# A change to a kernel

A Trainium2 kernel in raw Bass. Each change is traced through the code before it is run; then its result is given, and at the end why.

## The inputs

From the reference program:

~~~python
kernel_name = 'mk_conv_seq_d2_conv_nhwc384_r4_8acd6d'
~~~

The reference program's inputs, by name, type and shape:

~~~text
x: float32 [16, 16, 16, 96]
L0_conv_n1_g: float32 [96]
L0_conv_n1_b: float32 [96]
L0_conv_w_in: float32 [96, 192]
L0_conv_b_in: float32 [192]
L0_conv_k_conv: float32 [3, 3, 1, 192]
L0_conv_on_g: float32 [192]
L0_conv_on_b: float32 [192]
L0_conv_w_out: float32 [192, 96]
L0_conv_b_out: float32 [96]
L0_conv_n2_g: float32 [96]
L0_conv_n2_b: float32 [96]
L0_conv_w1: float32 [96, 384]
L0_conv_b1: float32 [384]
L0_conv_w2: float32 [384, 96]
L0_conv_b2: float32 [96]
L1_conv_norm1_scale: float32 [96]
L1_conv_norm1_bias: float32 [96]
L1_conv_Wu: float32 [96, 96]
L1_conv_bu: float32 [96]
L1_conv_Wg: float32 [96, 96]
L1_conv_bg: float32 [96]
L1_conv_A: float32 [96, 96]
L1_conv_norm2_scale: float32 [96]
L1_conv_norm2_bias: float32 [96]
L1_conv_mlp_w1: float32 [96, 384]
L1_conv_mlp_b1: float32 [384]
L1_conv_mlp_w2: float32 [384, 96]
L1_conv_mlp_b2: float32 [96]
~~~

## The kernel

This version passes the check below. Parts that the changes do not touch are left out, as marked.

~~~python
from contextlib import ExitStack
import concourse.bass as bass
from concourse import mybir
F32 = mybir.dt.float32
F32R = mybir.dt.float32r
ALU = mybir.AluOpType
ACT = mybir.ActivationFunctionType
IMAGES, SIDE, D = 16, 16, 96
INNER, HIDDEN, STEPS = 2 * D, 4 * D, 8
DECAY, GAIN = 0.6, 0.4
P = 128
TOKENS = SIDE * SIDE
TILES = IMAGES // 2
TILE = 2 * TOKENS
CHUNKS = TILE // P
HB = INNER - P
HJ = HIDDEN // P
ROW = SIDE + 2
IMG = (SIDE + 1) * ROW
BANK = 512
AT_A = BANK - IMG
AT_B = ROW + 2
TAPS = [(dy, dx) for dy in (-1, 0, 1) for dx in (-1, 0, 1)]
# ... lines 24 to 26 left out
T_BANK = 0
V_BANK = 6
# ... lines 29 to 31 left out
WO_COPIES = 5
L1_COPIES = 8
L1_HIGH = 4
COLS = (["n1_g", "n1_b", "b_inA", "b_inB"] + [f"kA{t}" for t in range(9)] + [f"kB{t}" for t in range(9)]
        + ["on_gA", "on_gB", "on_bA", "on_bB", "n2_g", "n2_b", "b1_0", "b1_1", "b1_2",
# ... lines 37 to 43 stand in the diff
def peeled(i, k):
    return isinstance(i, int) and i == k
def is_last(t):
    return peeled(t, TILES - 1)
def wait(engine, sem, count):
    if not isinstance(count, int) or count > 0:
        engine.wait_ge(sem, count)
def build(nc, x, cols_d, rows_d, w0_d, w1_d, mix_d, ident_d, out):
    x_d = x.rearrange("(t i p) f -> t p i f", i=2, p=P)
    out_d = out.rearrange("(t i p) f -> t p i f", i=2, p=P)
    with ExitStack() as ctx:
        def sb(name, cols, dt=F32, rows=P):
            return ctx.enter_context(nc.sbuf_tensor(name, [rows, cols], dt))
# ... lines 57 to 60 left out
        bank = {b: ctx.enter_context(nc.psum_tensor(f"bank{b}", [P, 512], F32)) for b in (0, 1, 4, 5)}
        bank[2], bank[3] = pA[:, 0:BANK], pA[:, BANK:2 * BANK]
        bank[6], bank[7] = pM[:, 0:BANK], pM[:, BANK:2 * BANK]
        pB = bank[1]
        cols = sb("cols", len(COLS))
        rows = sb("rows", 3 * D)
        w0 = sb("w0", 1248)
        w1 = sb("w1", 960)
        mix = sb("mix", 2 * TOKENS)
# ... lines 70 to 75 stand in the diff
            ("wi_h", 384), ("w1_h", 384), ("m1_h", 384), ("ug_h", 2 * D)))
        wi_l, w1_l, m1_l, ug_l = (sb(n, c, F32R) for n, c in (
            ("wi_l", 384), ("w1_l", 384), ("m1_l", 384), ("ug_l", 2 * D)))
        woA_f, woB_f = sb("woA_f", D), sb("woB_f", D)
        woA, woBB = sb("woA", D), sb("woBB", 2 * D)
        woB0, woB1 = woBB[:, 0:D], woBB[:, D:2 * D]
        a_half, lhs_ug, lhs_m1 = sb("a_half", D), sb("lhs_ug", D), sb("lhs_m1", D)
        bias = sb("bias", 16)
        brow, brow_p, wo_mean = sb("brow", D), sb("brow_p", D), sb("wo_mean", D)
        B = {n: bias[:, k:k + 1] for k, n in enumerate(
            ["b1_0", "b1_1", "b1_2", "m1_0", "m1_1", "m1_2", "u", "g", "u_neg_half", "g_half"])}
        def col(name, n=P):
            k = COLS.index(name)
            return cols[0:n, k:k + 1]
        x_all = sb("x_all", TILES * CHUNKS * D)
        st1, var1, rs1 = sb("st1", 12), sb("var1", 4), sb("rs1", 4)
# ... lines 92 to 100 left out
        cA = [sb(f"cA{k}", (2 * SIDE + 1) * SIDE) for k in range(2)]
        cB = [sb(f"cB{k}", TOKENS) for k in range(2)]
        local = sb("local", 2 * 2 * INNER)
        mixed = sb("mixed", 2 * 2 * INNER)
        mcA, mcB = sb("mcA", TILE), sb("mcB", TOKENS)
        xb, x2 = sb("xb", CHUNKS * D), sb("x2", CHUNKS * D)
        hid = sb("hid", HJ * TILE)
# ... lines 108 to 110 left out
        x4, x4b, y = sb("x4", CHUNKS * D), sb("x4b", CHUNKS * D), sb("y", CHUNKS * D)
        hid1 = sb("hid1", HJ * TILE)
        s = {n: sem(n) for n in (
# ... lines 114 to 120 stand in the diff
            "bn2_step", "var2_ready", "ln2_step", "xn2_ready", "x2b_ready", "tr2_done", "x2_split", "x2_lo",
            "hid_psum", "gelu_done", "w2_done", "x3_ready",
            "bn3_step", "var3_ready", "ln3_step", "xn3_ready", "tr3_done", "x3_split", "x3_lo", "gu_psum",
# ... lines 124 to 129 left out
        def half(h):
            return slice(h * TOKENS, (h + 1) * TOKENS)
        def rec(k, h):
            return bank[REC_BANK[2 * h + k % 2]][0:D, 0:TOKENS]
        def run(engine, body0, body1, turn, head=lambda i: None):
            for i in range(-2, 3):
                body0(i)
            for i in range(3, TILES - 2):
                body0(i)
            for i in range(TILES - 2, TILES + 1):
# ... lines 140 to 144 left out
            for i in range(3, TILES - 2):
                body1(i)
            for i in range(TILES - 2, TILES + 2):
                body1(i)
        def ln2_bank(t):
            return bank[1 if t >= TILES - 2 else 0]
        def w_out_bank(t):
            return bank[1 if t >= TILES - 1 else 0]
# ... lines 153 to 159 left out
            return v[0:D, :].rearrange("c (i p a) -> c i a p", i=2, a=2)
        def scan_psum():
# ... lines 162 to 167 stand in the diff
            shifted = (p_home(c)[:, atA:atA + (2 * SIDE + 1) * ROW], pB[:, atB:atB + SIDE * ROW])
            return [(acc[c % 2][:, :].rearrange("c (r w) -> c r w", w=SIDE),
                     src.rearrange("c (r w) -> c r w", w=ROW)[:, :, 0:SIDE])
                    for acc, src in zip((cA, cB), shifted)]
        def image(p, at):
            return p[:, at:at + SIDE * ROW].rearrange("c (r w) -> c r w", w=ROW)[:, :, 0:SIDE]
        @block.sync
        def _(sp):
# ... lines 176 to 186 left out
            sp.dma_start(w1[:, :], w1_d).then_inc(s["w1_loaded"], 16)
            for t in range(3, TILES):
                load_x(t)
            for t in range(TILES):
                sp.wait_ge(s["y_ready"], t + 1)
                sp.dma_start(out_d[t], y[:, :].rearrange("p (i f) -> p i f", i=2)).then_inc(s["y_stored"], 16)
            sp.wait_ge(s["y_stored"], 16 * TILES)
        @block.gpsimd
        def _(pool):
            pool.memset(ones[:, :], 1.0).then_inc(s["ones_set"], 1)
# ... lines 197 to 202 left out
            ones_row = ones[D:D + 1, :].unsqueeze(1).broadcast_to([1, CHUNKS, P])
            for k, (row, op) in enumerate(((xh1, ALU.mult), (xl1, ALU.subtract))):
# ... lines 205 to 210 left out
            def inverse_std(rs, var, step):
                pool.tensor_tensor(rs[:, :], var[:, :], power[:, :], ALU.pow).then_inc(step, 1)
            def minus_mean(ng, st, step):
                pool.tensor_tensor(ng[:, :], st[:, 1:12:3], minus[:, :], ALU.mult).then_inc(step, 1)
            def normalize(xn, v, ng, rs, ready):
                for k in range(CHUNKS):
                    pool.tensor_scalar(xn[:, k * D:(k + 1) * D], v[:, k * D:(k + 1) * D], ng[:, k:k + 1],
                                       rs[:, k:k + 1], ALU.add, ALU.mult).then_inc(ready, 1)
            def add_row(res, v, row, ready):
# ... lines 220 to 225 stand in the diff
                for lhs, name in ((lhs_ug, "s3"), (lhs_m1, "s4")):
                    pool.tensor_scalar(lhs[0:D, :], ident[0:D, 0:D], -1.0 / D, col(name, D), ALU.add, ALU.mult)\
                        .then_inc(s["lhs1_ready"], 1)
# ... lines 229 to 232 left out
            def setup_w_out():
                pool.wait_ge(s["wo_copied"], WO_COPIES)
                pool.wait_ge(s["rows_loaded"], 16)
                pool.tensor_tensor(brow[:, :], brow_p[:, :], rows[:, 0:D], ALU.add).then_inc(s["brow_ready"], 1)
                pool.wait_ge(s["onb_ready"], 4)
                for k, (res, v, lo, hi) in enumerate(((woA, woA_f, 0, P), (woB0, woB_f, 0, HB),
                                                      (woB1, woB_f, HB, P))):
                    wait(pool, s["wo_ready"], k)
                    pool.tensor_tensor(res[lo:hi, :], v[lo:hi, :], wo_mean[lo:hi, :], ALU.add)\
                        .then_inc(s["wo_ready"], 1)
                pool.wait_ge(s["wo_ready"], 3)
            def setup2():
                for count, low, v, high in ((3, ug_l, ug_f, ug_h), (4, m1_l, m1_f, m1_h)):
                    pool.wait_ge(s["prep_high"], count)
                    pool.tensor_tensor(low[0:D, :], v[0:D, :], high[0:D, :].bitcast(F32), ALU.subtract)\
# ... lines 248 to 253 stand in the diff
                    split_low(xl1, xc1, xh1).then_inc(s["x1_lo"], 1)
                if tile_known(g):
                    pool.wait_ge(s["x2_split"], 2 * g + 2)
                    wait(pool, s["hid_psum"], 3 * g)
# ... lines 258 to 267 stand in the diff
                    pool.wait_ge(s["varm_ready"], m + 1)
# ... lines 269 to 275 stand in the diff
                    inverse_std(rs2, var2, s["ln2_step"])
                    wait(pool, s["tr2_done"], m)
# ... lines 278 to 280 left out
                if tile_known(c):
                    pool.wait_ge(s["x_loaded"], 16 * c + 16)
                    if peeled(i, 0):
                        setup_w_out()
# ... lines 285 to 287 left out
            def ln3_std(n):
                if tile_known(n):
                    pool.wait_ge(s["var3_ready"], n + 1)
                    wait(pool, s["xn3_ready"], 4 * n)
                    inverse_std(rs3, var3, s["ln3_step"])
# ... lines 293 to 298 left out
            def head(i):
                if i == TILES - 2:
                    ln3_std(0)
                if i == TILES - 1:
                    ln3_std(1)
            def turn():
                body0(TILES + 1)
# ... lines 306 to 308 left out
            def body1(i):
                n, c, m = i + 2, i, i - 1
                if tile_known(m):
                    pool.wait_ge(s["var4_ready"], m + 1)
                    wait(pool, s["xn4_ready"], 4 * m)
                    inverse_std(rs4, var4, s["ln4_step"])
# ... lines 315 to 322 left out
        def _(act):
            act.dma_start(cols[:, :], cols_d).then_inc(s["cols_loaded"], 16)
            act.dma_start(ident[:, :], ident_d).then_inc(s["ident_loaded"], 16)
            act.dma_start(rows[:, :], rows_d.broadcast_to([P, 3 * D])).then_inc(s["rows_loaded"], 16)
            def split_high(xc, xh, src, done):
                act.activation(xc, src, ACT.Copy).then_inc(done, 1)
                act.activation(xh, src, ACT.Copy).then_inc(done, 1)
            def w0s(name, n=P):
                return w0[0:n, W0[name][0]:W0[name][1]]
            def setup_on():
                act.wait_ge(s["cols_loaded"], 16)
                act.wait_ge(s["ones_set"], 1)
                for res, name in ((onbA, "on_bA"), (onbB, "on_bB")):
                    act.activation(res[:, :], ones[:, :], ACT.Copy, scale=col(name)).then_inc(s["onb_ready"], 1)
                act.wait_ge(s["w0_loaded"], 16)
                for res, w, name in ((woA_f, "w_outA", "on_gA"), (woB_f, "w_outB", "on_gB")):
                    act.activation(res[:, :], w0s(w), ACT.Copy, scale=col(name)).then_inc(s["onb_ready"], 1)
            def setup_w1():
                act.wait_ge(s["w0_rest_loaded"], 16)
                act.activation(w1_f[0:D, :], w0s("w1", D), ACT.Copy, scale=col("n2_g", D)).then_inc(s["w1_high"], 1)
                act.wait_ge(s["w1_high"], 1)
# ... lines 344 to 354 stand in the diff
                act.activation(a_half[0:D, :], w1[0:D, W1["A"][0]:W1["A"][1]], ACT.Copy, scale=0.5)\
# ... lines 356 to 370 stand in the diff
                    act.activation(B[name][0:D], B[source][0:D], ACT.Copy, scale=scale)\
                       .then_inc(s["prep_high"], 1)
                act.activation(ug_h[0:D, :], ug_f[0:D, :], ACT.Copy).then_inc(s["prep_high"], 1)
                act.activation(m1_h[0:D, :], m1_f[0:D, :], ACT.Copy).then_inc(s["prep_high"], 1)
            def gelu0(g, banks, parts=range(HJ)):
                if 0 in parts:
                    wait(act, s["w2_done"], g)
                for j in parts:
                    act.wait_ge(s["hid_psum"], 3 * g + j + 1)
                    act.activation(hid[:, j * TILE:(j + 1) * TILE], bank[banks[j]][:, :], ACT.Gelu,
                                   bias=B[f"b1_{j}"]).then_inc(s["gelu_done"], 1)
            def split3(f):
                if tile_known(f):
# ... lines 384 to 386 left out
                    act.activation(xh3[0:D, :], bank[T_BANK][0:D, :], ACT.Copy).then_inc(s["x3_split"], 1)
            def normalize1(n):
                if not tile_known(n):
                    return
                act.wait_ge(s["ln1_step"], n + 1)
                act.wait_ge(s["x_loaded"], 16 * n + 16)
                wait(act, s["trx_done"], n)
                xt = x_tile(n)
                for k in range(CHUNKS):
                    act.activation(xn1[:, k * D:(k + 1) * D], xt[:, k * D:(k + 1) * D], ACT.Copy,
                                   scale=rs1[:, k:k + 1]).then_inc(s["xn1_ready"], 1)
            def first_taps(f, groups=(0, 1)):
                if not tile_known(f):
                    return
# ... lines 401 to 406 stand in the diff
            def body0(i):
                n, f, m, g = i + 2, i + 1, i - 1, i - 2
                if tile_known(m):
                    for k in range(2):
                        if k == 0:
                            act.wait_ge(s["cT_done"], 2 * m + 2)
                            wait(act, s["mix_done"], 2 * m)
                        act.activation(local[:, k * 384:(k + 1) * 384], bank[4 + k][:, 0:384],
# ... lines 415 to 421 stand in the diff
                    if peeled(f, 0):
# ... lines 423 to 428 stand in the diff
                    wait(act, s["hid_psum"], 3 * g)
                    split_high(xc2[0:D, :], xh2[0:D, :], ln2_bank(g)[0:D, :], s["x2_split"])
                if tile_known(m):
                    wait(act, s["mtr_done"], m)
                    wait(act, s["varm_ready"], m)
                    for a in range(2):
# ... lines 435 to 440 stand in the diff
                    act.activation(mcA[:, :], bank[4][:, :], ACT.Copy).then_inc(s["mc_ready"], 1)
                    act.activation(mcB[:, :], bank[5][:, 0:TOKENS], ACT.Copy).then_inc(s["mc_ready"], 1)
# ... lines 443 to 470 stand in the diff
            def evac_gu(c):
                if tile_known(c):
# ... lines 473 to 475 left out
                    act.activation(th[c % 2][0:D, :], bank[g_bank][0:D, :], ACT.Tanh, bias=B["g_half"][0:D],
                                   scale=0.5).then_inc(s["gu_ready"], 1)
                    act.wait_ge(s["gu_psum"], 2 * c + 2)
                    act.activation(nu[c % 2][0:D, :], bank[u_bank][0:D, :], ACT.Identity,
                                   bias=B["u_neg_half"][0:D], scale=-0.5).then_inc(s["gu_ready"], 1)
            def scale_rows(xn, v, rs, ready):
                for k in range(CHUNKS):
                    act.activation(xn[:, k * D:(k + 1) * D], v[:, k * D:(k + 1) * D], ACT.Copy,
                                   scale=rs[:, k:k + 1]).then_inc(ready, 1)
# ... lines 485 to 496 left out
            def turn():
                body0(TILES + 1)
                split3(1)
                gelu0(TILES - 1, M1_BANK)
                act.preload_act_table(ACT.Gelu_apprx_tanh)
            def body1(i):
                f, c, m, g = i + 1, i, i - 1, i - 2
                def gelu(j):
                    if tile_known(g):
# ... lines 506 to 508 left out
                        act.activation(hid1[:, j * TILE:(j + 1) * TILE], bank[M1_BANK[j]][:, :],
                                       ACT.Gelu_apprx_tanh, bias=B[f"m1_{j}"]).then_inc(s["gelu1_done"], 1)
# ... lines 511 to 517 left out
                if tile_known(m):
# ... lines 519 to 521 left out
                    act.activation(xh4[0:D, :], bank[T_BANK][0:D, :], ACT.Copy).then_inc(s["x4_split"], 1)
# ... lines 523 to 525 left out
        def _(dve):
            def pairs(v):
                return [v[:, 2 * a * D:2 * (a + 1) * D].rearrange("p (j c) -> p c j", j=2) for a in range(2)]
            def stats(st, var, sources, width, eps, step, ready, t, between=lambda a: None):
# ... lines 530 to 534 left out
                dve.tensor_scalar(var[:, :], st[:, 2:12:3], 1.0 / width, eps, ALU.mult, ALU.add).then_inc(ready, 1)
            def setup_p():
                for p in (bank[2], bank[3], pB, bank[6], bank[7]):
                    dve.memset(p[:, :], 0.0).then_inc(s["p_zero"], 1)
            def setup_lhs():
                dve.wait_ge(s["cols_loaded"], 16)
                dve.wait_ge(s["ident_loaded"], 16)
                dve.tensor_scalar(lhs_w[0:D, 0:D], ident[0:D, 0:D], -1.0 / D, col("n1_g", D),
                                  ALU.add, ALU.mult).then_inc(s["lhs_ready"], 1)
                dve.tensor_copy(lhs_w[0:D, D:D + 1], col("n1_b", D)).then_inc(s["lhs_ready"], 1)
                dve.wait_ge(s["pads_zero"], 2)
                dve.tensor_copy(lhs_bA[:, D:D + 1], col("b_inA")).then_inc(s["lhs_ready"], 1)
                dve.tensor_copy(lhs_bB[:, D:D + 1], col("b_inB")).then_inc(s["lhs_ready"], 1)
            def setup_w_in():
                dve.wait_ge(s["lhs_psum"], 1)
                dve.tensor_copy(wi_h[0:D + 1, :], bank[5][0:D + 1, 0:384]).then_inc(s["wi_ready"], 1)
                dve.wait_ge(s["wi_ready"], 1)
                dve.tensor_tensor(wi_l[0:D + 1, :], bank[5][0:D + 1, 0:384],
                                  wi_h[0:D + 1, :].bitcast(F32), ALU.subtract).then_inc(s["wi_ready"], 1)
                dve.wait_ge(s["x1_split"], 2)
# ... lines 555 to 576 left out
            def head(i):
                if i == TILES - 2:
                    ln3_stats(0)
                if i == TILES - 1:
                    ln3_stats(1)
            def body0(i):
                n, c, m, e = i + 2, i, i - 1, i - 3
                def tap(k, groups=(0, 1)):
# ... lines 585 to 595 stand in the diff
                    setup_p()
                if peeled(i, -1):
                    setup_lhs()
                    setup_w_in()
                def ln1_stats(between=lambda grp: None):
                    dve.wait_ge(s["x_loaded"], 16 * n + 16)
                    wait(dve, s["ln1_step"], n)
                    stats(st1, var1, pairs(x_tile(n)), D, EPS0, s["bn1_step"], s["var1_ready"], n, between)
                if tile_known(n) and not peeled(i, 0):
                    ln1_stats(lambda grp: tap(1, [grp]))
# ... lines 606 to 611 left out
                if peeled(i, TILES):
# ... lines 613 to 617 left out
                def mixed_stats(a):
                    if tile_known(m):
# ... lines 620 to 622 left out
                        dve.bn_stats(stm[:, 6 * a:6 * a + 6],
                                     mixed[:, a * 2 * INNER:(a + 1) * 2 * INNER].rearrange("p (j c) -> p c j", j=2))\
# ... lines 625 to 629 left out
                if tile_known(m):
                    dve.wait_ge(s["bnm_step"], 2 * m + 2)
                    dve.tensor_scalar(varm[:, :], stm[:, 2:12:3], 1.0 / INNER, EPS0, ALU.mult, ALU.add)\
# ... lines 633 to 635 left out
                if peeled(i, TILES):
                    first_h(0)
                if tile_known(m):
# ... lines 639 to 643 left out
                    for k in range(CHUNKS):
                        at = 2 * (k % 2) + k // 2
                        dve.scalar_tensor_tensor(out=x2[:, k * D:(k + 1) * D], in0=w_out_bank(m)[:, k * D:(k + 1) * D],
                                                 scalar=rsm[:, at:at + 1], in1=xb[:, k * D:(k + 1) * D],
                                                 op0=ALU.mult, op1=ALU.add).then_inc(s["x2_ready"], 1)
# ... lines 649 to 651 left out
            def step(c, k, halves=(0, 1)):
                if tile_known(c):
                    if k in (0, 2) and 0 in halves:
                        wait(dve, s["hs_step"], 2 * c - 1 + k // 2)
                    for h in halves:
                        dve.wait_ge(s["step_done"], HALF_STEPS * c + 2 * k + h + 1)
                        dve.scalar_tensor_tensor(out=moved(c, k + 1)[0:D, half(h)], in0=th[c % 2][0:D, half(h)],
                                                 scalar=1.0, in1=step_bank(k, h), op0=ALU.add, op1=ALU.mult)\
                           .then_inc(s["q_ready"], 1)
            def first_h(c):
                dve.wait_ge(s["gu_ready"], 2 * c + 2)
                wait(dve, s["h8_ready"], 2 * (c - 1))
                dve.scalar_tensor_tensor(out=hs[c % 2][0:D, :], in0=th[c % 2][0:D, :], scalar=-1.0,
                                         in1=nu[c % 2][0:D, :], op0=ALU.add, op1=ALU.mult).then_inc(s["q_ready"], 1)
# ... lines 666 to 672 left out
            def turn():
# ... lines 674 to 682 left out
                residual3(TILES - 1, bank[T_BANK])
# ... lines 684 to 719 left out
        def _(pe):
            def wc0(name, lo=0, hi=None, n=P):
                a, b = W0[name]
                return w0[0:n, a + lo:b if hi is None else a + hi]
            def wc1(name, lo=0, hi=None, n=P):
                a, b = W1[name]
                return w1[0:n, a + lo:b if hi is None else a + hi]
            def setup_w_in():
                pe.wait_ge(s["w_in_loaded"], 16)
                pe.wait_ge(s["lhs_ready"], 4)
                pe.matmul(bank[5][0:D + 1, 0:384], lhs_w[0:D, :], wc0("w_in", n=D), start=True, stop=True)
                pe.matmul(bank[5][0:D + 1, 0:P], lhs_bA[:, :], ident[:, :], start=False, stop=True,
                          skip_group_check=True)
                pe.matmul(bank[5][0:D + 1, P:P + HB], lhs_bB[0:HB, :], ident[0:HB, 0:HB], start=False, stop=True,
                          skip_group_check=True)
                pe.matmul(bank[5][0:D + 1, 3 * P - HB:3 * P], lhs_bB[0:HB, :], ident[0:HB, 0:HB], start=False,
                          stop=True, skip_group_check=True).then_inc(s["lhs_psum"], 1)
            def keep_warm(count):
                pe.wait_ge(s["ones_set"], 1)
                moving = ones[:, :].unsqueeze(1).broadcast_to([P, 2, P])
# ... lines 740 to 771 stand in the diff
                    if by_chunk is not None:
                        pe.wait_ge(by_chunk, k + 1)
                    last = pe.transpose(dst[0:D, k * P:(k + 1) * P], src[:, k * D:(k + 1) * D], ident[:, :])
                last.then_inc(done, 1)
            def three_passes(dst, wh, wl, xh, xl, first=True, last=True):
                pe.matmul(dst, wh, xh, start=first, stop=False)
                pe.matmul(dst, wh, xl, start=False, stop=False)
                return pe.matmul(dst, wl, xh, start=False, stop=last)
# ... lines 780 to 787 left out
            def mlp2(e, j, psum):
                pe.wait_ge(s["gelu_done"], 3 * e + max(j + 1, 2))
                for k in range(CHUNKS):
                    last = pe.matmul(psum[:, k * D:(k + 1) * D],
                                     hid[:, j * TILE + k * P:j * TILE + (k + 1) * P],
                                     wc0("w2", j * D, (j + 1) * D), start=(j == 0 and k == 0),
                                     stop=(j == HJ - 1), skip_group_check=True)
                if j == HJ - 1:
                    last.then_inc(s["w2_done"], 1)
            def ln3_transposes(f):
                pe.wait_ge(s["xn3_ready"], 4 * f + 4)
                if peeled(f, 0):
                    pe.wait_ge(s["x2_ready"], 4 * (TILES - 1))
                elif peeled(f, 1):
# ... lines 802 to 805 left out
            def gu(f, k):
                if k == 0:
                    pe.wait_ge(s["x3_lo"], f + 1)
# ... lines 809 to 815 stand in the diff
            def ln2_transposes(g):
                pe.wait_ge(s["xn2_ready"], 4 * g + 4)
                pe.wait_ge(s["x2_ready"], 4 * g + 4)
# ... lines 819 to 825 stand in the diff
                    if peeled(c, 0) and k == 0:
                        pe.wait_ge(s["mc_ready"], 2 * TILES)
# ... lines 828 to 833 left out
            def w_in_wait(f, n):
                if n == 0:
                    pe.wait_ge(s["x1_split"], 2 * f + 2)
                    if f == 0:
                        pe.wait_ge(s["wi_ready"], 2)
                        pe.wait_ge(s["x_rows_set"], 2)
                        pe.wait_ge(s["p_zero"], P_BANKS)
# ... lines 841 to 850 stand in the diff
                        last = pe.matmul(image(p_home(f), AT_A + im * IMG), w[0:D + 1, 0:P],
                                         x_[0:D + 1, im * TOKENS:(im + 1) * TOKENS],
# ... lines 853 to 859 stand in the diff
                                         x_[0:D + 1, im * TOKENS:(im + 1) * TOKENS],
                                         start=im == 0 and n == 0, stop=im == 1 and n == 2)
                last.then_inc(s["p_psum"], 1)
            def body0(i):
# ... lines 864 to 879 stand in the diff
                                                    acc[:, at + k * P:at + (k + 1) * P], ident[:, :])
# ... lines 881 to 900 stand in the diff
                if peeled(i, TILES):
                    ln3_transposes(0)
                if tile_known(g):
                    ln2_transposes(g)
                if tile_known(m):
# ... lines 906 to 908 left out
                    for a in range(2):
                        for k in range(2):
                            last = pe.matmul(bank[4 + a][:, 0:384],
# ... lines 912 to 923 stand in the diff
                    for im in range(2):
                        for a in range(2):
                            src = mixed[:, a * 384 + 2 * P * im:a * 384 + 2 * P * im + P]
                            k = 2 * im + a
                            pe.transpose(bank[4][:, k * P:(k + 1) * P], src, ident[:, :])
                    for a in range(2):
                        last = pe.transpose(bank[5][:, a * P:(a + 1) * P], mixed[:, a * 384 + P:a * 384 + 2 * P],
                                            ident[:, :])
                    last.then_inc(s["mtr_done"], 1)
                if peeled(i, TILES):
                    gu(0, 0)
# ... lines 935 to 945 stand in the diff
                                  start=(k == 0), stop=False, skip_group_check=True)
                    pe.wait_ge(s["mc_ready"], 2 * m + 2)
                    for a in range(2):
                        pair = w_out_bank(m)[:, 0:384].rearrange("p (i a c) -> p a i c", i=2, a=2)[:, a]
                        last = pe.matmul(pair, mcB[:, a * P:(a + 1) * P], woBB[:, :], start=False, stop=True,
                                         skip_group_check=True)
                    last.then_inc(s["wout_done"], 1)
                if mlp1_now:
                    pe.wait_ge(s["gelu_done"], 3 * g + 1)
# ... lines 955 to 963 stand in the diff
                rec_step(0, 0)
                mlp2(last - 1, 0, bank[7])
                rec_step(0, 1)
                mlp2(last - 1, 1, bank[7])
                rec_step(0, 2)
                mlp2(last - 1, 2, bank[7])
                ln2_transposes(last)
# ... lines 971 to 973 left out
                mlp1(last, 0, bank[M1_BANK[0]])
                pe.wait_ge(s["x3_ready"], last)
                mlp1(last, 1, bank[M1_BANK[1]])
                rec_step(0, 5)
                mlp1(last, 2, bank[M1_BANK[2]])
                pe.wait_ge(s["x3_lo"], 2)
                mlp2(last, 0, bank[T_BANK])
                rec_step(0, 6)
                mlp2(last, 1, bank[T_BANK])
                mlp2(last, 2, bank[T_BANK])
# ... lines 984 to 991 left out
            def body1(i):
                f, c, m, g = i + 1, i, i - 1, i - 2
                def m1(j):
                    if tile_known(g):
# ... lines 996 to 998 left out
                        elif tile_known(c):
# ... lines 1000 to 1003 left out
                def m2(j):
                    if tile_known(g):
                        pe.wait_ge(s["gelu1_done"], 3 * g + j + 1)
                        for k in range(CHUNKS):
                            last = pe.matmul(bank[V_BANK][:, k * D:(k + 1) * D],
                                             hid1[:, j * TILE + k * P:j * TILE + (k + 1) * P],
                                             wc1("m2", j * D, (j + 1) * D), start=(j == 0 and k == 0),
                                             stop=(j == HJ - 1), skip_group_check=True)
                        if j == HJ - 1:
                            last.then_inc(s["m2_done"], 1)
                m1(0)
                if tile_known(m):
                    if peeled(m, 0):
                        pe.wait_ge(s["x3_ready"], TILES)
                    else:
                        pe.wait_ge(s["x4_lo"], m)
                    for k in range(CHUNKS):
                        if k % 2 == 0:
                            pe.wait_ge(s["h8_ready"], 2 * m + 1 + k // 2)
                        last = pe.transpose(bank[T_BANK][:, k * D:(k + 1) * D], h8[0:D, k * P:(k + 1) * P],
                                            ident[0:D, 0:D])
                    last.then_inc(s["trh_done"], 1)
                m1(1)
# ... lines 1027 to 1052 left out
def kernel(**inputs):
# ... lines 1054 to 1068 left out
    taps = a["L0_conv_k_conv"].reshape(9, INNER)
# ... lines 1070 to 1083 left out
    w1 = np.zeros((P, 960), np.float32)
# ... lines 1085 to 1102 left out
~~~

## The check

Each version is built for the chip and then run in the instruction-level simulator with its race detector on. The run must end, and the outputs must be finite and agree with the reference within bounds. A version can fail by a data race, a semaphore race, a deadlock, NaN or inf, wrong values, a read of memory that it has not written, or a refusal by the build. The simulator fills memory that was never written with NaN and refuses most reads of bytes that still belong to an earlier tile. The race detector takes semaphore waits and drains, with what follows from them, as order. Queue order serves between TensorE's matmuls and transposes, except in the row-tile case below; on another engine it does not order a compute instruction's write after an earlier compute instruction's read, whatever the distance. It also counts as data races, when nothing orders them, two engines on one PSUM bank and 32-partition quadrant, reads included; two matmuls from different row tiles of one tiling mode into one bank and quadrant; and two Pool instructions in which different Q7 cores both read or both write the same 16 partitions, the cores being counted from each operand's start partition. A wait on an engine's compute instruction covers its earlier compute instructions. Most reads of SBUF or PSUM bytes last written under another tensor's name are refused, padding included.

## Change 1, to the kernel above

~~~diff
--- before.py
+++ after.py
@@ -37,7 +37,7 @@
            "s3", "c3", "bu", "bg", "s4", "c4", "m1_0", "m1_1", "m1_2"])
 W0 = {"w_in": (0, 384), "w_outA": (384, 480), "w_outB": (480, 576), "w1": (576, 960), "w2": (960, 1248)}
 W0_EARLY = 576
-WARM_UP, WARM_BETWEEN = 5, 4
+WARM_UP, TAPS_AHEAD = 5, 3
 W1 = {"Wu": (0, 96), "Wg": (96, 192), "A": (192, 288), "m1": (288, 672), "m2": (672, 960)}
 def tile_known(t):
     return not isinstance(t, int) or 0 <= t < TILES
@@ -70,6 +70,7 @@
         ident = sb("ident", P)
         ones = sb("ones", P)
         onbA, onbB = sb("onbA", P), sb("onbB", P)
+        p_first, diag = sb("p_first", AT_B + IMG + ROW + 2), sb("diag", 9 * P)
         w1_f, m1_f, ug_f = sb("w1_f", 384), sb("m1_f", 384), sb("ug_f", 2 * D)
         lhs_w, lhs_bA, lhs_bB = sb("lhs_w", D + 1), sb("lhs_bA", D + 1), sb("lhs_bB", D + 1)
         wi_h, w1_h, m1_h, ug_h = (sb(n, c, F32R) for n, c in (
@@ -114,7 +115,7 @@
             "cols_loaded", "ident_loaded", "w_in_loaded", "rows_loaded", "w0_loaded", "w0_rest_loaded", "mix_loaded",
             "w1_loaded", "ones_set", "pads_zero", "x_rows_set", "p_zero", "lhs_ready", "lhs_psum", "wi_ready",
             "onb_ready", "wo_psum", "wo_copied", "wo_ready", "brow_ready", "w1_high", "w1_low",
-            "lhs1_ready", "l1_psum", "l1_copied", "prep_high", "prep_low",
+            "lhs1_ready", "diag_ready", "first_b_psum", "first_b_ready", "l1_psum", "l1_copied", "prep_high", "prep_low",
             "x_loaded", "bn1_step", "var1_ready", "ln1_step", "xn1_ready", "trx_done", "x1_split", "x1_lo",
             "p_psum", "tap0_done", "conv_step", "cT_done", "local_ready", "mix_done", "mixed_ready",
             "bnm_step", "varm_ready", "lnm_step", "mtr_done", "mc_ready", "wout_done", "xb_ready", "x2_ready",
@@ -162,6 +163,8 @@
             return bank[0][0:D, :].rearrange("c (i a p) -> c i a p", i=2, a=2)
         def p_home(c):
             return pM if c == 1 else pA
+        def conv_count(c, k, grp):
+            return k if c == 0 else 16 * c - 8 + 2 * k - 1 + grp
         def tap_views(c, k):
             dy, dx = TAPS[k]
             atA, atB = AT_A + dy * ROW + dx, AT_B + dy * ROW + dx
@@ -220,6 +223,12 @@
                 pool.tensor_tensor(res.rearrange("p (k c) -> p k c", c=D),
                                    v.rearrange("p (k c) -> p k c", c=D),
                                    row.unsqueeze(1).broadcast_to([P, CHUNKS, D]), ALU.add).then_inc(ready, 1)
+            def setup_diag():
+                pool.wait_ge(s["cols_loaded"], 16)
+                pool.wait_ge(s["ident_loaded"], 16)
+                for k in range(9):
+                    pool.tensor_scalar(diag[:, k * P:(k + 1) * P], ident[:, :], col(f"kB{k}"), None, ALU.mult)\
+                        .then_inc(s["diag_ready"], 1)
             def setup_lhs1():
                 pool.wait_ge(s["cols_loaded"], 16)
                 pool.wait_ge(s["ident_loaded"], 16)
@@ -248,6 +257,14 @@
                         .then_inc(s["prep_low"], 1)
             def body0(i):
                 n, f, c, m, g = i + 2, i + 1, i, i - 1, i - 2
+                def ln1_std():
+                    pool.wait_ge(s["var1_ready"], n + 1)
+                    wait(pool, s["xn1_ready"], 4 * n)
+                    inverse_std(rs1, var1, s["ln1_step"])
+                if peeled(i, -1):
+                    setup_diag()
+                if peeled(i, 1):
+                    ln1_std()
                 if tile_known(f) and not peeled(f, 0):
                     pool.wait_ge(s["x1_split"], 2 * f + 2)
                     wait(pool, s["p_psum"], 2 * f)
@@ -258,10 +275,8 @@
                     split_low(xl2, xc2, xh2).then_inc(s["x2_lo"], 1)
                 if tile_known(g):
                     add_row(x_tile(g), x2[:, :], rows[:, D:2 * D], s["x2b_ready"])
-                if tile_known(n):
-                    pool.wait_ge(s["var1_ready"], n + 1)
-                    wait(pool, s["xn1_ready"], 4 * n)
-                    inverse_std(rs1, var1, s["ln1_step"])
+                if tile_known(n) and not peeled(i, 1):
+                    ln1_std()
                 if peeled(i, -1):
                     setup_lhs1()
                 if tile_known(m):
@@ -269,7 +284,7 @@
                     inverse_std(rsm, varm, s["lnm_step"])
                     if peeled(i, 1):
                         setup_w1_low()
-                    if peeled(i, 2):
+                    if peeled(i, 3):
                         setup2()
                     pool.wait_ge(s["var2_ready"], m + 1)
                     minus_mean(ng2, st2, s["ln2_step"])
@@ -344,11 +359,11 @@
                 act.activation(w1_h[0:D, :], w1_f[0:D, :], ACT.Copy).then_inc(s["w1_high"], 1)
             def setup_w_out():
                 act.wait_ge(s["wo_psum"], 1)
-                act.activation(brow_p[:, :], bank[4][:, P:P + D], ACT.Copy).then_inc(s["wo_copied"], 1)
-                act.activation(wo_mean[:, :], bank[4][:, 2 * P:2 * P + D], ACT.Copy, scale=-1.0 / INNER)\
+                act.activation(brow_p[:, :], bank[0][:, P:P + D], ACT.Copy).then_inc(s["wo_copied"], 1)
+                act.activation(wo_mean[:, :], bank[0][:, P + D:P + 2 * D], ACT.Copy, scale=-1.0 / INNER)\
                    .then_inc(s["wo_copied"], 1)
                 for j in range(HJ):
-                    act.activation(B[f"b1_{j}"], bank[4][:, j:j + 1], ACT.Identity, bias=col(f"b1_{j}"))\
+                    act.activation(B[f"b1_{j}"], bank[0][:, j:j + 1], ACT.Identity, bias=col(f"b1_{j}"))\
                        .then_inc(s["wo_copied"], 1)
             def setup1():
                 act.wait_ge(s["w1_loaded"], 16)
@@ -356,15 +371,15 @@
                    .then_inc(s["l1_copied"], 1)
                 act.wait_ge(s["l1_psum"], 1)
                 for k, name in enumerate(("u", "g")):
-                    act.activation(B[name][0:D], bank[5][0:D, 2 * D + k:2 * D + k + 1], ACT.Identity,
+                    act.activation(B[name][0:D], bank[0][0:D, HJ + k:HJ + k + 1], ACT.Identity,
                                    bias=col(f"b{name}", D)).then_inc(s["l1_copied"], 1)
                 for j in range(HJ):
-                    act.activation(B[f"m1_{j}"], bank[5][:, 2 * D + 2 + j:2 * D + 3 + j], ACT.Identity,
+                    act.activation(B[f"m1_{j}"], bank[0][:, HJ + 2 + j:HJ + 3 + j], ACT.Identity,
                                    bias=col(f"m1_{j}")).then_inc(s["l1_copied"], 1)
-                act.activation(ug_f[0:D, :], bank[5][0:D, 0:2 * D], ACT.Copy).then_inc(s["l1_copied"], 1)
+                act.activation(ug_f[0:D, :], bank[0][0:D, P + 2 * D:P + 4 * D], ACT.Copy).then_inc(s["l1_copied"], 1)
             def setup_m1():
                 act.wait_ge(s["l1_psum"], 2)
-                act.activation(m1_f[0:D, :], bank[4][0:D, 0:384], ACT.Copy).then_inc(s["l1_copied"], 1)
+                act.activation(m1_f[0:D, :], bank[7][0:D, 0:384], ACT.Copy).then_inc(s["l1_copied"], 1)
             def setup2():
                 act.wait_ge(s["l1_copied"], L1_COPIES)
                 for name, source, scale in (("u_neg_half", "u", -0.5), ("g_half", "g", 0.5)):
@@ -401,6 +416,10 @@
                 for grp in groups:
                     acc, src = tap_views(f, 0)[grp]
                     act.wait_ge(s["p_psum"], 2 * f + 1 + grp)
+                    if peeled(f, 0) and grp == 1:
+                        act.activation(p_first[:, :], pB[:, 0:p_first.shape[1]], ACT.Copy)\
+                           .then_inc(s["tap0_done"], 1)
+                        continue
                     wait(act, s["cT_done"], 2 * (f - 2) + 1 + grp)
                     act.activation(acc, src, ACT.Copy, scale=col(("kA0", "kB0")[grp]))\
                        .then_inc(s["tap0_done"], 1)
@@ -415,7 +434,7 @@
                                        ACT.Copy).then_inc(s["local_ready"], 1)
                 if peeled(i, TILES):
                     split3(0)
-                if tile_known(f):
+                def split1():
                     act.wait_ge(s["trx_done"], f + 1)
                     wait(act, s["x1_lo"], f)
                     wait(act, s["p_psum"], 2 * f)
@@ -423,6 +442,12 @@
                         act.activation(scan_order(xh1), scan_psum(), ACT.Copy).then_inc(s["x1_split"], 2)
                     else:
                         split_high(scan_order(xc1), scan_order(xh1), scan_psum(), s["x1_split"])
+                if peeled(i, 1):
+                    normalize1(2)
+                    setup_w_out()
+                    setup1()
+                elif tile_known(f):
+                    split1()
                 if tile_known(g):
                     act.wait_ge(s["tr2_done"], g + 1)
                     wait(act, s["x2_lo"], g)
@@ -435,6 +460,8 @@
                         act.wait_ge(s["mix_done"], 2 * m + a + 1)
                         act.activation(mixed[:, a * 384:(a + 1) * 384], bank[4 + a][:, 0:384],
                                        ACT.Copy).then_inc(s["mixed_ready"], 1)
+                if peeled(i, 1):
+                    split1()
                 if tile_known(m):
                     act.wait_ge(s["mtr_done"], m + 1)
                     wait(act, s["wout_done"], m)
@@ -443,28 +470,27 @@
                 first_w_in = peeled(i, -1)
                 if first_w_in:
                     first_taps(f)
-                if peeled(i, 0):
-                    setup_w_out()
-                    first_taps(f, [0])
                 if peeled(i, 1):
                     setup_w1()
                 if peeled(i, 2):
+                    setup_m1()
+                if peeled(i, 3):
                     setup2()
                 if peeled(i, TILES):
                     evac_gu(0)
                     normalize3(1)
                 if tile_known(g) and not is_last(g):
                     gelu0(g, (6, 7, 6), (0, 1))
-                normalize1(n)
+                if not peeled(i, 0):
+                    normalize1(n)
                 if tile_known(g) and not is_last(g):
                     gelu0(g, (6, 7, 6), (2,))
                 if first_w_in:
                     setup_on()
-                if peeled(i, 0):
-                    setup1()
-                    setup_m1()
-                    first_taps(f, [1])
-                elif not first_w_in:
+                else:
+                    if peeled(i, 0):
+                        act.wait_ge(s["first_b_psum"], 1)
+                        act.activation(cB[0][:, :], bank[4][:, 0:TOKENS], ACT.Copy).then_inc(s["first_b_ready"], 1)
                     first_taps(f)
                 if peeled(i, TILES - 1):
                     normalize3(0)
@@ -585,11 +611,13 @@
                     if not tile_known(c):
                         return
                     for grp in groups:
+                        if peeled(c, 0) and grp == 1:
+                            continue
                         acc, src = tap_views(c, k)[grp]
                         if k == 1:
                             dve.wait_ge(s["tap0_done"], 2 * c + 1 + grp)
                         else:
-                            dve.wait_ge(s["conv_step"], 16 * c + 2 * k - 3 + grp)
+                            dve.wait_ge(s["conv_step"], conv_count(c, k - 1, grp))
                         dve.scalar_tensor_tensor(out=acc, in0=src, scalar=col(f"k{'AB'[grp]}{k}"), in1=acc,
                                                  op0=ALU.mult, op1=ALU.add).then_inc(s["conv_step"], 1)
                 if peeled(i, -2):
@@ -740,32 +768,42 @@
                 for _ in range(count):
                     pe.matmul(bank[4][:, 0:2 * P].rearrange("p (k c) -> p k c", c=P), ones[:, :], moving,
                               start=True, stop=True)
+            def first_conv_b(taps):
+                pe.wait_ge(s["tap0_done"], 2)
+                for k in taps:
+                    pe.wait_ge(s["diag_ready"], k + 1)
+                    dy, dx = TAPS[k]
+                    last = pe.matmul(bank[4][:, 0:TOKENS].rearrange("c (r w) -> c r w", w=SIDE),
+                                     diag[:, k * P:(k + 1) * P], image(p_first, AT_B + dy * ROW + dx),
+                                     start=k == 0, stop=k == 8)
+                    if k == 8:
+                        last.then_inc(s["first_b_psum"], 1)
             def setup_w_out():
                 pe.wait_ge(s["w0_loaded"], 16)
                 pe.wait_ge(s["w0_rest_loaded"], 16)
                 pe.wait_ge(s["onb_ready"], 4)
                 for j in range(HJ):
-                    pe.matmul(bank[4][:, j:j + 1], wc0("w1", j * P, (j + 1) * P, D), col("n2_b", D),
+                    pe.matmul(bank[0][:, j:j + 1], wc0("w1", j * P, (j + 1) * P, D), col("n2_b", D),
                               start=True, stop=True)
-                pe.matmul(bank[4][:, P:P + D], onbA[:, :], wc0("w_outA"), start=True, stop=False)
-                pe.matmul(bank[4][:, P:P + D], onbB[0:HB, :], wc0("w_outB", n=HB), start=False, stop=True)
-                pe.matmul(bank[4][:, 2 * P:2 * P + D], ones[:, :], woA_f[:, :], start=True, stop=False)
-                pe.matmul(bank[4][:, 2 * P:2 * P + D], ones[0:HB, :], woB_f[0:HB, :], start=False, stop=True)\
+                pe.matmul(bank[0][:, P:P + D], onbA[:, :], wc0("w_outA"), start=True, stop=False)
+                pe.matmul(bank[0][:, P:P + D], onbB[0:HB, :], wc0("w_outB", n=HB), start=False, stop=True)
+                pe.matmul(bank[0][:, P + D:P + 2 * D], ones[:, :], woA_f[:, :], start=True, stop=False)
+                pe.matmul(bank[0][:, P + D:P + 2 * D], ones[0:HB, :], woB_f[0:HB, :], start=False, stop=True)\
                   .then_inc(s["wo_psum"], 1)
             def setup1():
                 pe.wait_ge(s["w1_loaded"], 16)
-                pe.wait_ge(s["wi_ready"], 2)
+                pe.wait_ge(s["x1_split"], 4)
                 pe.wait_ge(s["lhs1_ready"], 2)
-                pe.matmul(bank[5][0:D, 2 * D:2 * D + 1], wc1("Wu", n=D), col("c3", D), start=True, stop=True)
-                pe.matmul(bank[5][0:D, 2 * D + 1:2 * D + 2], wc1("Wg", n=D), col("c3", D), start=True, stop=True)
+                pe.matmul(bank[0][0:D, HJ:HJ + 1], wc1("Wu", n=D), col("c3", D), start=True, stop=True)
+                pe.matmul(bank[0][0:D, HJ + 1:HJ + 2], wc1("Wg", n=D), col("c3", D), start=True, stop=True)
                 for j in range(HJ):
-                    pe.matmul(bank[5][:, 2 * D + 2 + j:2 * D + 3 + j], wc1("m1", j * P, (j + 1) * P, D),
+                    pe.matmul(bank[0][:, HJ + 2 + j:HJ + 3 + j], wc1("m1", j * P, (j + 1) * P, D),
                               col("c4", D), start=True, stop=True)
-                pe.matmul(bank[5][0:D, 0:2 * D], lhs_ug[0:D, :], w1[0:D, 0:2 * D], start=True, stop=True)\
+                pe.matmul(bank[0][0:D, P + 2 * D:P + 4 * D], lhs_ug[0:D, :], w1[0:D, 0:2 * D], start=True, stop=True)\
                   .then_inc(s["l1_psum"], 1)
             def setup2():
-                pe.wait_ge(s["wo_copied"], WO_COPIES)
-                pe.matmul(bank[4][0:D, 0:384], lhs_m1[0:D, :], wc1("m1", n=D), start=True, stop=True)\
+                pe.wait_ge(s["conv_step"], conv_count(1, 8, 0))
+                pe.matmul(bank[7][0:D, 0:384], lhs_m1[0:D, :], wc1("m1", n=D), start=True, stop=True)\
                   .then_inc(s["l1_psum"], 1)
             def transposes(dst, src, done, by_chunk=None):
                 for k in range(CHUNKS):
@@ -809,7 +847,7 @@
                     if peeled(f, 0):
                         pe.wait_ge(s["prep_high"], L1_HIGH)
                         pe.wait_ge(s["prep_low"], 2)
-                        pe.wait_ge(s["conv_step"], 16 * TILES)
+                        pe.wait_ge(s["conv_step"], conv_count(TILES - 1, 8, 1))
                 w = slice((1, 0)[k] * D, ((1, 0)[k] + 1) * D)
                 three_passes(bank[gu_bank(f)[k]][0:D, :], ug_h[0:D, w], ug_l[0:D, w],
                              xh3[0:D, :], xl3[0:D, :]).then_inc(s["gu_psum"], 1)
@@ -819,7 +857,7 @@
                 if g < TILES - 2:
                     pe.wait_ge(s["x1_split"], 2 * min(g + 3, TILES - 1) + 2)
                 elif g == TILES - 2:
-                    pe.wait_ge(s["conv_step"], 16 * TILES)
+                    pe.wait_ge(s["conv_step"], conv_count(TILES - 1, 8, 1))
                 transposes(ln2_bank(g), xn2, s["tr2_done"])
             def rec_step(c, k):
                 if tile_known(c):
@@ -841,10 +879,8 @@
                 if n == 2:
                     pe.wait_ge(s["x1_lo"], f + 1)
             def w_in_a(f):
-                if f == 2:
-                    pe.wait_ge(s["conv_step"], 15)
-                elif f > 2:
-                    pe.wait_ge(s["conv_step"], 16 * f - 1)
+                if f >= 2:
+                    pe.wait_ge(s["conv_step"], conv_count(0 if f == 2 else f - 1, 8, 0))
                 for n, (w, x_) in enumerate(passes):
                     w_in_wait(f, n)
                     for im in range(2):
@@ -853,7 +889,10 @@
                                          start=n == 0, stop=n == 2)
                 last.then_inc(s["p_psum"], 1)
             def w_in_b(f):
-                wait(pe, s["conv_step"], 16 * f)
+                if f == 1:
+                    pe.wait_ge(s["tap0_done"], 2)
+                elif f > 1:
+                    pe.wait_ge(s["conv_step"], conv_count(f - 1, 8, 1))
                 for im in range(2):
                     for n, (w, x_) in enumerate(passes):
                         last = pe.matmul(image(pB, AT_B), w[0:D + 1, P * (im + 1):P * (im + 2)],
@@ -864,16 +903,16 @@
                 f, m, g, e = i + 1, i - 1, i - 2, i - 3
                 if peeled(i, -2):
                     keep_warm(WARM_UP)
-                if peeled(i, 1):
-                    pe.wait_ge(s["wo_copied"], WO_COPIES)
-                    pe.wait_ge(s["l1_copied"], L1_COPIES)
                 if tile_known(e):
                     mlp2(e, 0, bank[7])
                 if tile_known(m):
                     wait(pe, s["mc_ready"], 2 * m)
                     for grp, parts in enumerate((((0, cA[m % 2], 0), (2, cA[m % 2], 2 * P + SIDE)),
                                                  ((1, cB[m % 2], 0),))):
-                        pe.wait_ge(s["conv_step"], 16 * m + 15 + grp)
+                        if peeled(m, 0):
+                            pe.wait_ge(s["first_b_ready"], 1)
+                        if not peeled(m, 0) or grp == 0:
+                            pe.wait_ge(s["conv_step"], conv_count(m, 8, grp))
                         for k in range(2):
                             for part, acc, at in parts:
                                 last = pe.transpose(bank[4 + k][:, part * P:(part + 1) * P],
@@ -881,20 +920,30 @@
                         last.then_inc(s["cT_done"], 1)
                 if peeled(i, -1):
                     setup_w_in()
-                if peeled(i, 0):
-                    keep_warm(WARM_BETWEEN)
-                if tile_known(f):
+                def ln1_transposes():
                     if not peeled(f, 0):
                         pe.wait_ge(s["xn1_ready"], 4 * f + 4)
                     if peeled(f, 1):
                         pe.wait_ge(s["x1_lo"], 1)
+                    if peeled(f, 2):
+                        pe.wait_ge(s["wo_copied"], WO_COPIES)
+                        pe.wait_ge(s["l1_copied"], L1_COPIES - 1)
                     wait(pe, s["x1_split"], 2 * f)
                     wait(pe, s["x2_ready"], 4 * m)
                     if peeled(i, -1):
                         pe.wait_ge(s["ident_loaded"], 16)
                     transposes(bank[0], xn1, s["trx_done"], s["xn1_ready"] if peeled(f, 0) else None)
                 if peeled(i, 0):
+                    first_conv_b(range(TAPS_AHEAD))
+                if peeled(i, 1):
+                    setup1()
                     setup_w_out()
+                elif tile_known(f):
+                    ln1_transposes()
+                if peeled(i, 0):
+                    first_conv_b(range(TAPS_AHEAD, 9))
+                if peeled(i, 2):
+                    setup2()
                 if tile_known(e):
                     mlp2(e, 1, bank[7])
                     mlp2(e, 2, bank[7])
@@ -912,12 +961,14 @@
                                              mix[:, k * TOKENS + a * P:k * TOKENS + (a + 1) * P],
                                              local[:, k * 384:(k + 1) * 384], start=(k == 0), stop=(k == 1))
                         last.then_inc(s["mix_done"], 1)
+                if peeled(i, 1):
+                    ln1_transposes()
                 mlp1_now = tile_known(g) and not is_last(g)
                 if mlp1_now:
                     if peeled(g, 0):
                         pe.wait_ge(s["w1_high"], 2)
                         pe.wait_ge(s["w1_low"], 1)
-                        pe.wait_ge(s["conv_step"], 31)
+                        pe.wait_ge(s["conv_step"], conv_count(1, 8, 0))
                     mlp1(g, 0, bank[6])
                 if tile_known(m):
                     pe.wait_ge(s["mixed_ready"], 2 * m + 2)
@@ -935,11 +986,14 @@
                     gu(0, 1)
                 if mlp1_now:
                     wait(pe, s["x3_ready"], g)
+                    if peeled(g, 0):
+                        pe.wait_ge(s["l1_copied"], L1_COPIES)
                     mlp1(g, 1, bank[7])
                 if tile_known(m):
                     pe.wait_ge(s["mc_ready"], 2 * m + 1)
                     if peeled(m, 0):
                         pe.wait_ge(s["wo_ready"], 3)
+                        pe.wait_ge(s["x1_split"], 6)
                     wait(pe, s["x2_split"], 2 * m)
                     for k in range(CHUNKS):
                         pe.matmul(w_out_bank(m)[:, k * D:(k + 1) * D], mcA[:, k * P:(k + 1) * P], woA[:, :],
@@ -955,9 +1009,6 @@
                     mlp1(g, 2, bank[6])
                 if tile_known(f):
                     w_in_a(f)
-                    if peeled(i, 0):
-                        setup1()
-                        setup2()
                     w_in_b(f)
             def turn():
                 last = TILES - 1
~~~

### Trace

1. The diff, hunk by hunk.
- Constants: WARM_BETWEEN goes, TAPS_AHEAD = 3 comes.
- New SBUF tensors p_first (20 + 306 + 18 + 2 = 346 columns) and diag (1152 columns); new semaphores diag_ready, first_b_psum, first_b_ready.
- conv_count renumbers conv_step.
- Pool: setup_diag at i = -1; ln1_std moves to the top at i = 1; setup2 moves to i = 3.
- ACT: setup_w_out and setup1 read bank[0], setup_m1 reads bank[7]; first_taps copies pB into p_first for tile 0, group 1; split1 is deferred at i = 1; normalize1(2) moves to i = 1; cB[0] is copied from bank[4].
- DVE: group 1 taps of tile 0 are skipped.
- PE: first_conv_b into bank[4]; setup_w_out and setup1 into bank[0] at i = 1; setup2 into bank[7] at i = 2; renumbered conv_step waits; ln1_transposes deferred at i = 1; new waits on x1_split 6 and l1_copied.

2. conv_step counts. Tile 0 gives 8 increments, so conv_count(0,k) = k. Tile 1: tap 1 gives 9 and 10; the formula gives 16 - 8 + 2 - 1 = 9 and 10. conv_count(1,8,0) = 23 replaces 31; conv_count(7,8,1) = 120 = 8 + 7·16. w_in_a(2) waits for 8, w_in_a(3) for 39, w_in_b(2) for 24. All match the increments. For tile 0, tap k waits for k - 1, the previous tap on cA[0].

3. p_first and diag. Is every byte written before it is read? The ACT copy covers all 346 columns after `p_psum` 2, the last matmul of w_in_b(0). pB was zeroed by setup_p, and w_in_wait(0,0) waits on `p_zero`. image(p_first, at) runs at = 1 to 39, ending at 39 + 288 = 327 < 346. first_conv_b waits `tap0_done` 2 (the copy, second increment) and `diag_ready` k + 1. w_in_b(1) overwrites pB only after `tap0_done` 2. The nine Pool writes go to disjoint columns, every operand starting at partition 0, so each core stays on its own partitions. The sum is Σ kB_k[c] · p[c, shifted], the same as the DVE taps.

4. bank[4] at i = 0 and 1. keep_warm precedes first_conv_b on PE, full tiles. Between taps 2 and 3 the transposes go to bank[0]; the Trainium skill, "PSUM — Partial Sum Buffer", states that a first_mm write clears bits only in its own bank, so the group continues to accumulate. ACT reads bank[4] after `first_b_psum` 1. The PE transposes at i = 1 write bank[4] and read cB[0] after `first_b_ready` 1. cB[0] is next written by first_taps(2), on ACT, behind `p_psum` 6, which PE raises after those transposes.

5. bank[0] at i = 1. PE setup1 waits `x1_split` 4, the end of split1 for tile 1 (tile 0 gives 2, tile 1 two more), so the write-after-read is closed. It then writes columns 3..7 and 320..511 and raises `l1_psum` 1. PE setup_w_out follows, writing columns 0..2, 128..223, 224..319, and raises `wo_psum` 1. Columns are disjoint, and each group closes before the next start. Could ACT read bank[0] while PE still writes it? ACT at i = 1 runs `setup_w_out()` first, whose `wait_ge(s["wo_psum"], 1)` is on the last PE write to the bank; setup1's reads come after that wait in ACT's stream. The order is the reverse of PE's, and that makes it safe. Operands with 64 and 96 rows start at partition 0, so no second row tile of one mode enters the bank.

6. Refill of bank[0]. ln1_transposes(2) waits `wo_copied` 5 and `l1_copied` 7. Increments: a_half 1, u and g 2, m1_j 3, ug_f 1, total 7; setup_m1 gives the 8th. ACT split1(2) follows `trx_done` 3. The w_out matmuls for m = 0 now come after ln1_transposes(2), and `x1_split` 6 holds them until split1(2) has read the bank. ln1_transposes(3) waits `x2_ready` 4·1 = 4, the DVE reads of w_out for m = 0. ln2_transposes(0) waits `x1_split` 8, which ACT raises at i = 2 before its `tr2_done` wait.

7. Does i = 1 deadlock? ACT order: normalize1(2), setup_w_out, setup1, local copies, or local first as printed: the `local` copies for m = 0 stand at the top of body0, waiting `cT_done` 2. PE raises that before setup1, needing only `first_b_ready` and conv_step 8. normalize1(2) waits `ln1_step` 3 and `trx_done` 2. Pool's ln1_std for n = 2 stands at i = 0: it needs `var1_ready` 3 and `xn1_ready` 8 (normalize1(1), i = -1). The DVE stats for n = 2 at i = 0 are in lines left out. PE: mix, ln1_transposes(2) (needs `xn1_ready` 12 and the copies, all earlier on ACT), mixed transposes, then `wo_ready` 3. Pool's setup_w_out stands at i = 0 and waits `wo_copied` 5, which ACT gives at i = 1 after normalize1(2); Pool's ln1_std(2) is printed earlier in body0 than setup_w_out, so no cycle. ACT's normalize1(3) at the end of i = 1 needs Pool's ln1_std(3) at the top of i = 1, waiting `xn1_ready` 12 and `var1_ready` 4. DVE's stats for n = 3 interleave tap 1 of tile 1, needing `tap0_done` 4, given at ACT i = 0. No cycle appears.

8. rs1. ln1_std(3) overwrites rs1 after `xn1_ready` 12, the reads of normalize1(2). normalize1(3) rewrites xn1 after `trx_done` 3. Both closed.

9. bank[7] at i = 2. p_home(1) is pM, banks 6 and 7. PE setup2 waits conv_step 23, the last DVE read of pM; ACT's tap 0 of tile 1 precedes DVE tap 1 through `tap0_done`. ACT setup_m1 reads after `l1_psum` 2, the second increment. mlp1(0,1) overwrites bank[7] after `l1_copied` 8. Is there a cycle? ACT reaches setup_m1 only after `mtr_done` 2 and the mc copies for m = 1; PE raises `mtr_done` before the `l1_copied` wait, and `wout_done` 1 dates from i = 1. DVE's reads at tile 2 use pA. Is pM read again later? tap_views reads p_home(c), pM only for c = 1, so the padding overwritten at i = 2 is not needed.

10. Removed waits at PE i = 1 (`wo_copied`, `l1_copied`) guarded banks 4 and 5, which the setups no longer use. `wi_ready` 2 guarded bank[5]; w_in_wait(0,0) still waits on it earlier on PE. ACT setup2 at i = 3 waits `l1_copied` 8; Pool setup2 at i = 3 waits `prep_high` 3 and 4, and ACT reaches it without needing Pool's later i = 3 work, since `xn2_ready` for m = 2 is first needed at PE i = 4. brow is consumed in lines left out.

11. Semaphore levels. first_b_psum and first_b_ready have one increment each; diag_ready, l1_psum and l1_copied each come from one engine in order. Added SBUF is about 6 KiB a partition; the total cannot be formed.

12. Weighing. No printed line gives a certain fault. The riskiest new access is ACT reading bank[0] while PE fills it, closed by `act.wait_ge(s["wo_psum"], 1)` ahead of both copies; next is the w_out write, closed by `x1_split` 6. Remaining risk sits in the unprinted DVE order at i = 0 and 1 and in SBUF space. The version is expected to pass.

Verdict before the run: it passes the check (chance of passing: 72 in 100).

### Result

The version passed the check. It also gave the right result on a Trainium2 chip.

## Why change 1 passed

A near version failed with a data race:

~~~text
PsumBankConflict: PSUM bank conflict (core 0): Activation READ(bank0) and the earlier PE WRITE(bank0) both use PSUM bank 4, partitions 0-31, and nothing orders them: the earlier instruction is PE instruction #69 and engine Activation is only synchronized with PE instructions through #63.
Prior Instruction I-2192 :  PE Matmult out=[dt.float32@bank0_set+320:[[512, 96], [1, 192]]] in=[dt.float32@w1_set:[[960, 96], [1, 192]], dt.float32@lhs_ug_set:[[96, 96], [1, 96]]] start_tensor_calc=True stop_tensor_calc=True tile_size=(128, 128) tile_position=(0, 0)  update:S[l1_psum]++1
[cut]
~~~

From that version to this one:

~~~diff
--- before.py
+++ after.py
@@ -444,6 +444,6 @@
                         split_high(scan_order(xc1), scan_order(xh1), scan_psum(), s["x1_split"])
                 if peeled(i, 1):
+                    normalize1(2)
                     setup_w_out()
-                    normalize1(2)
                     setup1()
                 elif tile_known(f):
@@ -780,5 +780,4 @@
                         last.then_inc(s["first_b_psum"], 1)
             def setup_w_out():
-                pe.wait_ge(s["x1_split"], 4)
                 pe.wait_ge(s["w0_loaded"], 16)
                 pe.wait_ge(s["w0_rest_loaded"], 16)
@@ -794,5 +793,5 @@
             def setup1():
                 pe.wait_ge(s["w1_loaded"], 16)
-                pe.wait_ge(s["wi_ready"], 2)
+                pe.wait_ge(s["x1_split"], 4)
                 pe.wait_ge(s["lhs1_ready"], 2)
                 pe.matmul(bank[0][0:D, HJ:HJ + 1], wc1("Wu", n=D), col("c3", D), start=True, stop=True)
@@ -938,6 +937,6 @@
                     first_conv_b(range(TAPS_AHEAD))
                 if peeled(i, 1):
+                    setup1()
                     setup_w_out()
-                    setup1()
                 elif tile_known(f):
                     ln1_transposes()
~~~

The weakest place was bank[0] at i = 1. The change packs both setups' PE outputs into it: `setup1` writes columns 3..7 and 320..511, `setup_w_out` writes 0..2 and 128..319. The deciding rule comes from the check and the Trainium skill, "PSUM — Partial Sum Buffer": two engines on one bank and quadrant collide even at disjoint columns, and trn2 raises `PSUM_COLLISION`.

In this version PE runs `setup1()` and then `setup_w_out()`. The last matmul, which raises `wo_psum`, therefore ends all setup writes to the bank. ACT's first setup read stands behind `act.wait_ge(s["wo_psum"], 1)`, and a wait on a PE matmul covers PE's earlier matmuls.

The near version had PE run `setup_w_out()` first. ACT then read bank[0] with only that wait, synchronized through #63, while `setup1`'s six matmuls followed unordered. The message names the sixth, #69: I-2192, the 192-column write at bank0_set+320 that raises `l1_psum`. The ACT reader is not printed; it is likely the `brow_p` copy in `setup_w_out`.

The swap also makes `setup1` the first writer, so `pe.wait_ge(s["x1_split"], 4)` moved into it. The writes stand behind split1's reads of tile 1 even without it: w_in_wait(1, 0), earlier on PE at i = 0, already waits for `x1_split` 4. No version without it is shown. Another difference, `normalize1(2)` moved ahead of ACT's `setup_w_out()`, touches only SBUF.

The trace in hindsight. Step 5 decided it: it saw PE's order `setup1`, `setup_w_out` against ACT's `wo_psum` wait, the pair the near version broke. Two wordings are off, and neither touches the verdict. Step 7 first lists the `local` copies last on ACT at i = 1; the printed order, which it then gives, has them first. Step 6 says the w_out matmuls for m = 0 "now" follow ln1_transposes(2), but they followed those transposes before the change too, and their wait on `mc_ready` 1 already covers split1(2), which is earlier on ACT. The counts recompute: conv_count 8, 23, 24, 39 and 120; p_first 346 columns, read to 327; `l1_copied` 7 then 8; 1498 new columns, 5992 bytes. Step 7 rested on left-out lines for DVE's stats at i = 0, step 10 for the reader of brow, and step 11 could not form the SBUF total. The simulator pass settles those doubts for the check, and the chip run gave the right result.

To carry over. When a change packs several PE outputs into one PSUM bank, check that the other engine's first read is ordered behind the last matmul into that bank and quadrant, not only behind the one that wrote its columns, or that the later matmuls are ordered behind all of that engine's reads that come before them. Reordering the PE writers also changes which one comes first and so must stand behind the bank's earlier readers, by its own wait or by one earlier on PE.
